# First expert tile built on chip by a one-hot matmul, with the start of the expert loop re-ordered around the last router group

A Trainium2 kernel in raw Bass, reviewed for correctness before it was run.

## The reference

~~~python
import numpy as np
import jax
import jax.numpy as jnp
def _softmax(x, axis=-1):
    return jax.nn.softmax(x, axis=axis)
def _gelu(x):
    return jax.nn.gelu(x, approximate=True)
def _silu(x):
    return jax.nn.silu(x)
def _sigmoid(x):
    return jax.nn.sigmoid(x)
def _layernorm(x, axis=-1, eps=1e-05):
    m = jnp.mean(x, axis=axis, keepdims=True)
    v = jnp.var(x, axis=axis, keepdims=True)
    return (x - m) / jnp.sqrt(v + eps)
def _scatter_add(tgt, idx, src, axis=0):
    return tgt.at[idx].add(src)
def _segment_sum(src, seg, n):
    return jax.ops.segment_sum(src, seg, n)
kernel_name = 'mk_xattn_ffn_d1_seqx_r8_110481'
def setup_inputs(seed: int=0):
    np.random.seed(seed)
    _w = jnp.asarray
    def _rec_inputs():
        import jax
        import jax.numpy as jnp
        _rk = jax.random.key(seed)
        x = -0.0005207 + 1.001 * jax.random.normal(jax.random.fold_in(_rk, 1), (2, 512, 128), jnp.float32)
        _lenS = 512 - jax.random.randint(jax.random.fold_in(_rk, 7), (2,), 0, max(1, 512 // 4) + 1, jnp.int32)
        _lenS2 = 77 - jax.random.randint(jax.random.fold_in(_rk, 8), (2,), 0, max(1, 77 // 4) + 1, jnp.int32)
        _ctx_1024P = jax.random.normal(jax.random.fold_in(_rk, 11), (2, 16, 128), jnp.float32)
        _ctx_1024c = jax.random.dirichlet(jax.random.fold_in(_rk, 511), 0.3 * jnp.ones((16,), jnp.float32), (2, 77))
        _ctx_1024t = jnp.einsum('bsk,bkd->bsd', _ctx_1024c, _ctx_1024P)
        _ctx_1024t = _ctx_1024t * jax.lax.rsqrt(jnp.mean(jnp.square(_ctx_1024t)) + 1e-12) * 0.953939
        ctx_1024 = 4.13588e-05 + 0.999923 * (_ctx_1024t + 0.3 * jax.random.normal(jax.random.fold_in(_rk, 611), (2, 77, 128), jnp.float32))
        return (x, ctx_1024)
    x, ctx_1024 = _rec_inputs()
    def _L0_xattn_setup():
        import jax, jax.numpy as jnp
        import numpy as np
        DIM = 128
        DIM_CTX = 128
        DIM_HEAD = 64
        HEADS = 16
        INNER = DIM_HEAD * HEADS
        EPS = 1e-05
        def _split_heads(t):
            b, n, _ = t.shape
            return t.reshape(b, n, HEADS, DIM_HEAD).transpose(0, 2, 1, 3)
        key = jax.random.key(seed)
        ks = jax.random.split(key, 6)
        b, n, m = (2, 128, 512)
        x = jax.random.normal(ks[0], (b, n, DIM), dtype=jnp.float32)
        context = jax.random.normal(ks[1], (b, m, DIM_CTX), dtype=jnp.float32)
        W_q = jax.random.normal(ks[2], (DIM, INNER), dtype=jnp.float32) * DIM ** (-0.5)
        W_kv = jax.random.normal(ks[3], (DIM_CTX, 2 * INNER), dtype=jnp.float32) * DIM_CTX ** (-0.5)
        W_out = jax.random.normal(ks[4], (INNER, DIM), dtype=jnp.float32) * INNER ** (-0.5)
        ln_gamma = jnp.ones((DIM,), dtype=jnp.float32)
        ln_beta = jnp.zeros((DIM,), dtype=jnp.float32)
        return {'x': x, 'context': context, 'W_q': W_q, 'W_kv': W_kv, 'W_out': W_out, 'ln_gamma': ln_gamma, 'ln_beta': ln_beta}
    _L0_xattn_all = _L0_xattn_setup()
    _L0_xattn_in = {k: v for k, v in _L0_xattn_all.items() if k in ('W_q', 'W_kv', 'W_out', 'ln_gamma', 'ln_beta')}
    del _L0_xattn_all
    def _L0_ffn_setup():
        import jax, jax.numpy as jnp
        import numpy as np
        D_MODEL = 128
        D_FF = 512
        NUM_EXPERTS = 8
        TOP_K = 2
        key = jax.random.key(seed)
        ks = jax.random.split(key, 9)
        s = 0.02
        x = jax.random.normal(ks[0], (2, 256, D_MODEL), dtype=jnp.float32)
        Wg = jax.random.normal(ks[1], (D_MODEL, NUM_EXPERTS), dtype=jnp.float32) * s
        bg = jnp.zeros((NUM_EXPERTS,), dtype=jnp.float32)
        W1 = jax.random.normal(ks[2], (NUM_EXPERTS, D_MODEL, D_FF), dtype=jnp.float32) * s
        b1 = jnp.zeros((NUM_EXPERTS, D_FF), dtype=jnp.float32)
        W3 = jax.random.normal(ks[3], (NUM_EXPERTS, D_MODEL, D_FF), dtype=jnp.float32) * s
        b3 = jnp.zeros((NUM_EXPERTS, D_FF), dtype=jnp.float32)
        W2 = jax.random.normal(ks[4], (NUM_EXPERTS, D_FF, D_MODEL), dtype=jnp.float32) * s
        b2 = jnp.zeros((NUM_EXPERTS, D_MODEL), dtype=jnp.float32)
        return {'x': x, 'Wg': Wg, 'bg': bg, 'W1': W1, 'b1': b1, 'W3': W3, 'b3': b3, 'W2': W2, 'b2': b2}
    _L0_ffn_all = _L0_ffn_setup()
    _L0_ffn_in = {k: v for k, v in _L0_ffn_all.items() if k in ('Wg', 'bg', 'W1', 'b1', 'W3', 'b3', 'W2', 'b2')}
    del _L0_ffn_all
    return {'x': x, 'ctx_1024': ctx_1024, 'L0_xattn_W_q': _L0_xattn_in['W_q'], 'L0_xattn_W_kv': _L0_xattn_in['W_kv'], 'L0_xattn_W_out': _L0_xattn_in['W_out'], 'L0_xattn_ln_gamma': _L0_xattn_in['ln_gamma'], 'L0_xattn_ln_beta': _L0_xattn_in['ln_beta'], 'L0_ffn_Wg': _L0_ffn_in['Wg'], 'L0_ffn_bg': _L0_ffn_in['bg'], 'L0_ffn_W1': _L0_ffn_in['W1'], 'L0_ffn_b1': _L0_ffn_in['b1'], 'L0_ffn_W3': _L0_ffn_in['W3'], 'L0_ffn_b3': _L0_ffn_in['b3'], 'L0_ffn_W2': _L0_ffn_in['W2'], 'L0_ffn_b2': _L0_ffn_in['b2']}
def reference(x, ctx_1024, L0_xattn_W_q, L0_xattn_W_kv, L0_xattn_W_out, L0_xattn_ln_gamma, L0_xattn_ln_beta, L0_ffn_Wg, L0_ffn_bg, L0_ffn_W1, L0_ffn_b1, L0_ffn_W3, L0_ffn_b3, L0_ffn_W2, L0_ffn_b2):
    import jax
    import jax.numpy as jnp
    def _L0_xattn_ref(x, context, W_q, W_kv, W_out, ln_gamma, ln_beta):
        import jax, jax.numpy as jnp
        import numpy as np
        DIM = 128
        DIM_CTX = 128
        DIM_HEAD = 64
        HEADS = 16
        INNER = DIM_HEAD * HEADS
        EPS = 1e-05
        def _split_heads(t):
            b, n, _ = t.shape
            return t.reshape(b, n, HEADS, DIM_HEAD).transpose(0, 2, 1, 3)
        scale = DIM_HEAD ** (-0.5)
        mu = jnp.mean(x, axis=-1, keepdims=True)
        var = jnp.mean(jnp.square(x - mu), axis=-1, keepdims=True)
        xn = (x - mu) * jax.lax.rsqrt(var + EPS) * ln_gamma + ln_beta
        q = _split_heads(xn @ W_q) * scale
        kv = context @ W_kv
        k, v = jnp.split(kv, 2, axis=-1)
        k = _split_heads(k)
        v = _split_heads(v)
        sim = jnp.einsum('bhid,bhjd->bhij', q, k)
        attn = jax.nn.softmax(sim, axis=-1)
        out = jnp.einsum('bhij,bhjd->bhid', attn, v)
        b_, h_, n_, d_ = out.shape
        out = out.transpose(0, 2, 1, 3).reshape(b_, n_, h_ * d_)
        return out @ W_out
    def _L0_ffn_ref(x, Wg, bg, W1, b1, W3, b3, W2, b2):
        import jax, jax.numpy as jnp
        import numpy as np
        D_MODEL = 128
        D_FF = 512
        NUM_EXPERTS = 8
        TOP_K = 2
        logits = x @ Wg + bg
        probs = jax.nn.softmax(logits, axis=-1)
        top_v, top_i = jax.lax.top_k(probs, TOP_K)
        top_v = top_v / (top_v.sum(axis=-1, keepdims=True) + 1e-06)
        onehot = jax.nn.one_hot(top_i, NUM_EXPERTS, dtype=x.dtype)
        combine = jnp.einsum('bsk,bske->bse', top_v, onehot)
        out = jnp.zeros_like(x)
        for e in range(NUM_EXPERTS):
            h = jax.nn.silu(x @ W1[e] + b1[e]) * (x @ W3[e] + b3[e])
            out = out + combine[..., e:e + 1] * (h @ W2[e] + b2[e])
        return out
    x = x + _L0_xattn_ref(_layernorm(x, axis=-1), ctx_1024, L0_xattn_W_q, L0_xattn_W_kv, L0_xattn_W_out, L0_xattn_ln_gamma, L0_xattn_ln_beta)
    x = x + _L0_ffn_ref(_layernorm(x, axis=-1), L0_ffn_Wg, L0_ffn_bg, L0_ffn_W1, L0_ffn_b1, L0_ffn_W3, L0_ffn_b3, L0_ffn_W2, L0_ffn_b2)
    return x
_drawn_inputs = setup_inputs
def setup_inputs(seed=0):
    import zlib
    import numpy as np
    out = dict(_drawn_inputs(seed))
    spreads = {'L0_xattn_ln_gamma': (1.0, 0.2),
     'L0_xattn_ln_beta': (0.0, 0.285),
     'L0_ffn_bg': (0.0, 0.1),
     'L0_ffn_b1': (0.0, 0.8),
     'L0_ffn_b3': (0.0, 0.8),
     'L0_ffn_b2': (0.0, 0.517)}
    factors = {'L0_ffn_W1': 7.125, 'L0_ffn_W3': 7.068, 'L0_ffn_W2': 6.473}
    for name, (base, spread) in spreads.items():
        noise = np.random.default_rng([zlib.crc32(name.encode()), seed]).standard_normal(out[name].shape)
        drawn = base * np.exp(spread * noise) if base else spread * noise
        out[name] = jnp.asarray(drawn.astype(out[name].dtype))
    for name, factor in factors.items():
        out[name] = (out[name] * factor).astype(out[name].dtype)
    return out
~~~

## The kernel before

This version passed the check below.

Parts that the change does not touch are left out, as marked.

~~~python
from contextlib import ExitStack
import concourse.bass as bass
from concourse import mybir
F32 = mybir.dt.float32
F32R = mybir.dt.float32r
F16 = mybir.dt.float16
I32 = mybir.dt.int32
U32 = mybir.dt.uint32
ALU = mybir.AluOpType
ACT = mybir.ActivationFunctionType
AX = mybir.AxisListType
P = 128
BANK = 512
EPS = 1e-5
HALF_ROOT = -0.5
ROUND_128 = 1.5 * 2.0 ** 30
def build(nc, x, ctx_in, w_q, w_kv, w_out, gamma, beta, w_g, b_g, w_1, b_1, w_3, b_3, w_2, b_2, out):
    B, S, D = x.shape
    M = ctx_in.shape[1]
    INNER = w_q.shape[1]
    DH = 64
    H = INNER // DH
    PAIRS = H // 2
    E = w_1.shape[0]
    FF = w_1.shape[2]
    FC = FF // P
    T = B * S // P
    TB = S // P
    HM = H * M
    CH = -(-HM // P)
    N = B * S
    SCALE = DH ** -0.5
    assert D == P and TB * P == BANK and E == 8
    ctx = ExitStack()
    with ctx:
        def sb(name, shape, dt=F32):
            return ctx.enter_context(nc.sbuf_tensor(name, shape, dt))
        def sem(name):
            return ctx.enter_context(nc.semaphore(name))
        psum = ctx.enter_context(nc.psum_tensor("psum", [P, 8, BANK], F32))
        NT = (2 * N - E) // P + E
        K = 2
        PAD_ROW = N
        ROWS = 2 * N + P
        FIRST = 6
        FULL = -(-(K * FIRST * P - E * (P - 1)) // P)
# ... lines 47 to 66 left out
        VECS = 2
# ... lines 68 to 71 left out
        BR = E * FC
# ... lines 73 to 86 left out
        NP_ = 4
# ... lines 88 to 113 left out
        floor_i = sb("floor_i", [P, T, K], I32)
        q_of = sb("q_of", [P, T, K], F16)
        val = sb("val", [P, T, K])
        perm = sb("perm", [P, T * K, P], F16)
# ... lines 118 to 120 left out
        wg_c = sb("wg_c", [P, E])
        shift = sb("shift", [P, T])
        blocks = sb("blocks", [P, E])
        low_blocks = sb("low_blocks", [P, E, E])
        bounds = sb("bounds", [P, 2, E])
        pair_bounds = sb("pair_bounds", [P, FIRST * K, 2, E])
        pair_bound = sb("pair_bound", [P, FIRST * K, 2])
        start_1 = sb("start_1", [P, FIRST * K])
        hit_1 = sb("hit_1", [P, FIRST * K, FULL], F16)
        ended_1 = sb("ended_1", [1, FULL, E])
        room_left = sb("room_left", [P, E])
        taken_e = sb("taken_e", [P, E])
        taken_r = sb("taken_r", [P, E])
        pair_taken = sb("pair_taken", [P, FIRST * K, E])
        taken_of = sb("taken_of", [P, FIRST * K])
        gone = sb("gone", [P, FIRST * K])
        floor_2 = sb("floor_2", [P, T * K])
        base = sb("base", [P, E])
        based = sb("based", [P, T, K, E])
        start_of = sb("start_of", [P, T, K])
        tile_hit = sb("tile_hit", [P, T * K, NT - FULL], F16)
        idx = sb("idx", [P, NT], U32)
        unused = sb("unused", [P, NT - FULL])
# ... lines 144 to 153 left out
        WR = 4
# ... lines 155 to 157 left out
        xf_dram = nc.dram_tensor("xf_scratch", [ROWS, P], F32, kind="Internal")
        y_dram = nc.dram_tensor("y_scratch", [ROWS + NT * P, P], F32, kind="Internal")
        GR = 16
        YR = 6
# ... lines 162 to 164 left out
        XR = 3
# ... lines 166 to 189 left out
        st_free = sem("st_free")
        x2_ok = sem("x2_ok")
        G = len(groups)
        y_own = sem("y_own")
        mean_mm = sem("mean_mm")
        wg_ok = sem("wg_ok")
        shift_r = sem("shift_r")
        xf_ok = sem("xf_ok")
        hit_1_ok = sem("hit_1_ok")
        idx_1_mm = sem("idx_1_mm")
        idx_1_ok = sem("idx_1_ok")
        eid_1_ok = sem("eid_1_ok")
        xft_mm = sem("xft_mm")
        xft_ok = sem("xft_ok")
        lg_mm = sem("lg_mm")
        sel_ok = sem("sel_ok")
        rk_mm = sem("rk_mm")
        rk_read = sem("rk_read")
        perm_ok = sem("perm_ok")
        hit_ok = sem("hit_ok")
        idx_mm = sem("idx_mm")
        idx_ok = sem("idx_ok")
        eid_ok = sem("eid_ok")
# ... lines 213 to 235 left out
        PER = BANK // (B * M)
# ... lines 237 to 247 left out
        PB = 8
# ... lines 249 to 251 left out
        EARLY_VO = 2
        LEAD = 4
        LAG_T = 3
        halves = [range(0, TB), range(TB, T)]
        norms = [*halves, *groups]
        TWICE = len(halves)
        normed_by = [sum(len(g) for g in norms[:n + 1]) for n in range(len(norms))]
        Y_OWN = {T - 3: 3, T - 2: 4}
# ... lines 260 to 268 left out
        OWN = {("voT", 4): 3, ("voT", 5): 4}
        LATE = {("pT", TB, 0): 7, ("pT", TB, 1): 6, ("pT", TB, 2): 2, ("pT", TB + 1, 0): 4, ("pT", TB + 1, 1): 5, ("pT", TB + 1, 2): 0,
# ... lines 271 to 273 left out
        for key in stage:
            bank_of[key] = OWN.get(key, LATE.get(key, rotation[0]))
            if key not in OWN and key not in LATE:
                rotation.reverse()
            before[key] = next((k for k in stage[:slot[key]][::-1] if bank_of[k] == bank_of[key]), None)
        XT_AT = [psum[:, 3, :], psum[:, 3, :], psum[:, 6, :]]
        LG_AT = [psum[:, 1, 0:TB * E], psum[:, 1, 2 * P:2 * P + (FIRST - TB) * E],
                 psum[:, 1, 2 * P + (FIRST - TB) * E:2 * P + (T - TB) * E]]
        MEAN_AT = psum[:, 1, P:P + E]
        BIAS_AT = psum[:, 1, 3 * P:3 * P + 2 * BR]
        Y_AT = [psum[:, 7, 0:P], psum[:, 4, 0:P]]
        RANK_BANK = 5
        TOTALS = [psum[:, RANK_BANK, (T + n) * E:(T + n + 1) * E] for n in range(2)]
        FIRST_AT = psum[:, Y_OWN[T - 3], 0:FULL]
        OTHER_AT = psum[:, RANK_BANK, 2 * P:2 * P + NT - FULL]
        def y_bank(t):
            return psum[:, Y_OWN[t], 0:P] if t in Y_OWN else stage_bank(("y", t))[:, 0:P]
        OUT_PARTS = [slice(0, 2), slice(2, 4), slice(4, 6), slice(6, 8)]
        assert T == 8
        def stage_bank(key):
            return psum[:, bank_of[key], :]
        def rows(c):
            return min(P, HM - c * P)
        block = ctx.enter_context(nc.Block())
        @block.sync
        def _(sp):
# ... lines 300 to 328 left out
            for n, g in enumerate(groups):
                if n == 2:
                    sp.wait_ge(eid_1_ok, 1)
                    for j in range(WR):
                        expert_weights(j)
                sp.wait_ge(xf_ok, g.stop)
                if n == 2:
                    sp.wait_ge(zero_st, 16 * K * len(g))
                for k in range(K):
                    row = k * (N + P) + g.start * P
                    sp.dma_start(xf_dram[row:row + len(g) * P, :].rearrange("(t p) d -> p t d", p=P),
                                 xf[:, g.start:g.stop, :]).then_inc(xf_st[n // 2], 16)
            for j in range(WR, NT):
                if j == FULL:
# ... lines 343 to 352 left out
            for n, tiles in enumerate(OUT_PARTS):
                sp.wait_ge(o_ok, tiles.stop)
                sp.dma_start(out_v[:, tiles, :], xn[:, tiles, :]).then_inc(stored, 16)
            sp.wait_ge(stored, 16 * len(OUT_PARTS))
        @block.gpsimd
        def _(pool):
            pool.memset(ident[:, :], 0.0).then_inc(ident_z, 1)
            pool.wait_ge(ident_z, 1)
            pool.affine_select(out=ident[:, :], in_=ident[:, :], compare_op=ALU.not_equal, fill=1.0,
# ... lines 362 to 389 left out
            def rstd_step(n):
                tiles = slice(norms[n].start, norms[n].stop)
                pool.wait_ge(ln_mv, normed_by[n])
                if n < TWICE:
                    pool.tensor_scalar(rstd[:, tiles], mv[:, tiles, 1], 1.0 + EPS, EPS * EPS, ALU.mult, ALU.add).then_inc(ln_pool, 1)
                else:
                    pool.tensor_scalar(rstd[:, tiles], mv[:, tiles, 1], EPS, None, ALU.add).then_inc(ln_pool, 1)
                pool.wait_ge(ln_pool, 2 * n + 1)
                pool.tensor_tensor(rstd[:, tiles], rstd[:, tiles], neg_half[:, tiles], ALU.pow).then_inc(ln_pool, 1)
# ... lines 399 to 405 left out
            for t in range(T):
# ... lines 407 to 411 left out
                pool.tensor_tensor(prob[:, t % NP_, :].rearrange("p (h m) -> p h m", h=H),
                                   prob[:, t % NP_, :].rearrange("p (h m) -> p h m", h=H),
                                   rowsum[:, t, :].rearrange("p (h o) -> p h o", o=1).broadcast_to([P, H, M]),
                                   ALU.mult).then_inc(s_norm, 1)
                if t == 0:
                    second = slice(TB, T)
                    pool.wait_ge(st_free, slot[("xnT", 2)] + 1)
                    pool.tensor_scalar(xn_hi[:, second, :], xnT[:, second, :], 1.0, 1.0, ALU.mult, ALU.mult).then_inc(xn_split, 1)
                    pool.wait_ge(xn_split, 1)
                    pool.tensor_tensor(xn_lo[:, second, :], xnT[:, second, :], xn_hi[:, second, :].bitcast(F32),
                                       ALU.subtract).then_inc(xn_ok[2], 1)
            for n in range(TWICE + 1, TWICE + G - 1):
                rstd_step(n)
            def gather(j):
                if j == 0:
                    pool.wait_ge(idx_1_ok, 1)
                    pool.wait_ge(xf_st[0], 16 * (1 + K * 2))
                elif j == FULL:
                    pool.wait_ge(idx_ok, 1)
                    pool.wait_ge(xf_st[1], 16 * K)
                if j >= GR:
                    pool.wait_ge(xt_mm, j - GR + 1)
                pool.indirect_dma_start(xg[:, j % GR, :], None, xf_dram[:, :],
                                        bass.IndirectOffsetOnAxis(ap=idx[:, j:j + 1], axis=0)).then_inc(xg_ok[j % GR], 16)
            def scatter(j):
                pool.wait_ge(y_ok, j + 1)
                if j == FULL:
                    pool.wait_ge(row_ok, 1)
                rows_of = idx if j < FULL else out_row
                pool.indirect_dma_start(y_dram[:, :], bass.IndirectOffsetOnAxis(ap=rows_of[:, j:j + 1], axis=0),
                                        y_sb[:, j % YR, :], None).then_inc(y_st[j % YR], 16)
            AHEAD = 8
            for j in range(AHEAD):
                if j == 2:
                    rstd_step(TWICE + G - 1)
                gather(j)
            for j in range(NT):
                if j + AHEAD < NT:
                    gather(j + AHEAD)
                scatter(j)
        @block.scalar
        def _(act):
# ... lines 454 to 483 left out
            def empty_stage(key, dst, src):
                act.wait_ge(st_mm, slot[key] + 1)
                act.activation(dst, src, ACT.Copy).then_inc(st_free, 1)
            def empty_x2T(n):
                g = groups[n]
                act.wait_ge(xft_mm, n + 1)
                act.activation(xfT[:, 0:len(g) * P], XT_AT[n][:, 0:len(g) * P], ACT.Copy).then_inc(xft_ok, 1)
            def normed(n):
                g = groups[n]
                act.wait_ge(shift_r, n + 1)
                for t in g:
                    act.activation(xf[:, t, :], x2[:, t, :], ACT.Identity, scale=rstd[:, t:t + 1],
                                   bias=shift[:, t:t + 1]).then_inc(xf_ok, 1)
            def exps(t):
                act.wait_ge(s_sub, t + 1)
# ... lines 499 to 503 left out
            for i, (par, g) in enumerate(h_groups):
                act.wait_ge(st_mm, slot[("voT", i)] + 1)
                act.activation(head_cols(voT, par, g), bank_heads(stage_bank(("voT", i)), g), ACT.Copy).then_inc(st_free, 1)
                if i == 1:
                    exps(1)
# ... lines 509 to 539 left out
            empty_pT(TB + 1)
            empty_x2T(0)
            empty_y(TB)
            act.preload_act_table(ACT.Silu)
            normed(0)
            empty_pT(TB + 2)
            empty_x2T(1)
            empty_pT(TB + 3)
            normed(1)
            empty_x2T(2)
            normed(2)
            def expert_xT(j):
                act.wait_ge(xt_mm, j + 1)
                if j >= XR:
                    act.wait_ge(lin_mm, j - XR + 1)
                act.activation(xt[:, j % XR, :], psum[:, 6, 0:P], ACT.Copy).then_inc(xt_ok, 1)
            def gate_silu(j):
                if j == FULL:
                    act.wait_ge(eid_ok, 1)
                expert = act.value_load(eid[0:1, j:j + 1], min_val=0, max_val=E - 1)
                act.wait_ge(gate_mm, j + 1)
                if j >= 2:
                    act.wait_ge(h_ok, FC * (j - 1))
                for c in range(FC):
                    act.activation(silu[:, j % 2, c, :], psum[:, 2 * (j % 2), c * P:(c + 1) * P], ACT.Silu,
                                   bias=bias_col[:, 0, bass.ds(expert, 1), c]).then_inc(silu_ok, 1)
            expert_xT(0)
            expert_xT(1)
            act.wait_ge(eid_1_ok, 1)
            for j in range(NT):
                gate_silu(j)
                if j + 2 < NT:
                    expert_xT(j + 2)
            act.wait_ge(shift_ok, 1)
            act.activation(expo[:, :, :], shifted[:, :, :], ACT.Exp).then_inc(expo_ok, 1)
        @block.vector
        def _(dve):
            def copy_bank(n, kind, i):
                bank = psum[:, n % PB, :]
                dve.wait_ge(pre_mm, n + 1)
                par, g = h_groups[i]
                dve.wait_ge(pre_act, empties(n, "a"))
                dve.scalar_tensor_tensor(
                    out=head_cols(g_lo, par, g), in0=bank_heads(bank, g), scalar=SCALE,
                    in1=head_cols(g_hi, par, g).bitcast(F32), op0=ALU.mult, op1=ALU.subtract).then_inc(pre_dve, 1)
            stat = [0]
            def ln_stats(src, tiles):
# ... lines 587 to 592 left out
            def ln_apply(n, src, dst):
                dve.wait_ge(ln_pool, 2 * n + 2)
                for t in norms[n]:
                    dve.tensor_scalar(dst[:, t, :], src[:, t, :], mv[:, t, 0:1], rstd[:, t:t + 1],
                                      ALU.subtract, ALU.mult).then_inc(ln_out, 1)
            dve.wait_ge(ld["x0"], 16)
            ln_stats(x_sb, halves[0])
# ... lines 600 to 643 left out
            def late_stats(t):
                dve.wait_ge(x2_ok, t + 1)
                ln_stats(x2, [t])
            def add_direct(t):
                dve.wait_ge(*((y_own, t - T + 4) if t in Y_OWN else (st_mm, slot[("y", t)] + 1)))
                dve.tensor_tensor(x2[:, t, :], x_sb[:, t, :], y_bank(t), ALU.add).then_inc(x2_ok, 1)
                late_stats(t)
            def shifts(n):
                tiles = slice(groups[n].start, groups[n].stop)
                dve.wait_ge(ln_pool, 2 * (TWICE + n) + 2)
                dve.scalar_tensor_tensor(out=shift[:, tiles], in0=mv[:, tiles, 0], scalar=-1.0, in1=rstd[:, tiles],
                                         op0=ALU.mult, op1=ALU.mult).then_inc(shift_r, 1)
            def top_two(n):
                g = groups[n]
# ... lines 658 to 674 left out
            def ranks(n):
                g = groups[n]
                dve.wait_ge(rk_mm, n + 1)
                dve.tensor_tensor(ranked[:, g.start:g.stop, :, :], mask[:, g.start:g.stop, :, :],
                                  psum[:, RANK_BANK, g.start * E:g.stop * E].rearrange("p (t o e) -> p t o e", o=1, e=E)
                                  .broadcast_to([P, len(g), K, E]), ALU.mult).then_inc(rk_read, 1)
            def blocks_of(n):
                g = groups[n]
# ... lines 683 to 688 left out
                link(dve.tensor_tensor(val[:, g.start:g.stop, :], row_of[:, g.start:g.stop, :], q_of[:, g.start:g.stop, :],
                                       ALU.subtract))
            def one_hots(n, g=None):
                last = g is None or g.stop == groups[n].stop
                g = groups[n] if g is None else g
# ... lines 694 to 711 left out
            def first_tiles():
                link(dve.tensor_tensor(pair_bounds[:, :, :, :],
                                       masks[:, 0:PAIRS_1, :].rearrange("p n (o e) -> p n o e", o=1).broadcast_to([P, PAIRS_1, 2, E]),
                                       bounds[:, :, :].rearrange("p (o m) e -> p o m e", o=1).broadcast_to([P, PAIRS_1, 2, E]),
                                       ALU.mult))
                link(dve.tensor_reduce(pair_bound[:, :, :], pair_bounds[:, :, :, :], AX.X, ALU.add))
                link(dve.tensor_tensor(start_1[:, :], pair_bound[:, :, 0], floors[:, 0:PAIRS_1], ALU.add))
                link(dve.tensor_tensor(start_1[:, :], start_1[:, :], pair_bound[:, :, 1], ALU.min))
                link(dve.tensor_tensor(hit_1[:, :, :],
                                       iota_j[:, 0:FULL].rearrange("p (o j) -> p o j", o=1).broadcast_to([P, PAIRS_1, FULL]),
                                       start_1[:, :].rearrange("p (n o) -> p n o", o=1).broadcast_to([P, PAIRS_1, FULL]),
                                       ALU.is_equal))
                dve.tensor_tensor(hit_1[:, :, :], hit_1[:, :, :],
                                  vals[:, 0:PAIRS_1].rearrange("p (n o) -> p n o", o=1).broadcast_to([P, PAIRS_1, FULL]),
                                  ALU.mult).then_inc(hit_1_ok, 1)
            def first_experts():
                link(dve.tensor_tensor(ended_1[:, :, :], iota_j[0:1, 0:FULL].rearrange("p (j o) -> p j o", o=1).broadcast_to([1, FULL, E]),
                                       bounds[0:1, 1, :].rearrange("p (o e) -> p o e", o=1).broadcast_to([1, FULL, E]), ALU.is_gt))
                link(dve.tensor_reduce(eid_f[:, 0:FULL], ended_1[:, :, :], AX.X, ALU.add))
                dve.tensor_scalar(eid[:, 0:FULL], eid_f[:, 0:FULL], float(E - 1), None, ALU.min).then_inc(eid_1_ok, 1)
            def taken_blocks():
                link(dve.tensor_scalar(room_left[:, :], bounds[:, 0, :], -1.0, float(FULL * P), ALU.mult, ALU.add))
                link(dve.scalar_tensor_tensor(out=taken_e[:, :], in0=room_left[:, :], scalar=0.0, in1=blocks[:, :],
                                              op0=ALU.max, op1=ALU.min))
                link(dve.tensor_scalar(taken_r[:, :], taken_e[:, :], ROUND_128, None, ALU.add))
                link(dve.tensor_scalar(low_pad[:, :, E], taken_e[:, :], -1.0, float(FULL * P), ALU.mult, ALU.add))
                link(dve.tensor_tensor(pair_taken[:, :, :], masks[:, 0:PAIRS_1, :], over_pairs(taken_e[:, :], PAIRS_1), ALU.mult))
                link(dve.tensor_reduce(taken_of[:, :], pair_taken[:, :, :], AX.X, ALU.add))
                link(dve.tensor_tensor(gone[:, :], floors[:, 0:PAIRS_1], taken_of[:, :], ALU.is_lt))
                link(dve.scalar_tensor_tensor(out=floor_2[:, 0:PAIRS_1], in0=gone[:, :], scalar=float(2 * NT * P),
                                              in1=floors[:, 0:PAIRS_1], op0=ALU.mult, op1=ALU.add))
            def other_tiles():
                link(dve.tensor_copy(floor_2[:, PAIRS_1:T * K], floors[:, PAIRS_1:T * K]))
                link(dve.scalar_tensor_tensor(out=padded[:, :], in0=TOTALS[1], scalar=ROUND_128, in1=taken_r[:, :],
# ... lines 746 to 756 left out
                dve.tensor_tensor(tile_hit[:, :, :], tile_hit[:, :, :],
                                  vals.rearrange("p (n o) -> p n o", o=1).broadcast_to([P, T * K, NT - FULL]),
                                  ALU.mult).then_inc(hit_ok, 1)
            def other_experts():
                link(dve.tensor_tensor(end_e[:, :], base[0:1, :], padded[0:1, :], ALU.add))
                link(dve.tensor_tensor(end_e[:, :], end_e[:, :], taken_e[0:1, :], ALU.add))
                link(dve.tensor_tensor(ended[:, :, :], iota_j[0:1, FULL:NT].rearrange("p (j o) -> p j o", o=1).broadcast_to([1, NT - FULL, E]),
                                       end_e[:, :].rearrange("p (o e) -> p o e", o=1).broadcast_to([1, NT - FULL, E]), ALU.is_ge))
                link(dve.tensor_reduce(eid_f[:, FULL:NT], ended[:, :, :], AX.X, ALU.add))
                dve.tensor_scalar(eid[:, FULL:NT], eid_f[:, FULL:NT], float(E - 1), None, ALU.min).then_inc(eid_ok, 1)
            def other_rows():
                dve.wait_ge(idx_mm, 1)
                dve.tensor_scalar(idx[:, FULL:NT], OTHER_AT, row_base[:, 0:1], None, ALU.add).then_inc(idx_ok, 1)
                link(dve.scalar_tensor_tensor(out=unused[:, :], in0=OTHER_AT, scalar=0.0, in1=iota_pad[:, FULL:NT],
                                              op0=ALU.is_equal, op1=ALU.mult))
# ... lines 772 to 781 left out
            late_stats(4)
            add_direct(5)
            ranks(0)
            blocks_of(0)
            one_hots(0, range(0, TB // 2))
            shifts(1)
            top_two(1)
            one_hots(0, range(TB // 2, TB))
            ranks(1)
            full_blocks()
            first_experts()
            blocks_of(1)
            one_hots(1)
            first_tiles()
            add_direct(6)
            dve.wait_ge(idx_1_mm, 1)
            dve.tensor_scalar(idx[:, 0:FULL], FIRST_AT, row_base[:, 0:1], None, ALU.add).then_inc(idx_1_ok, 1)
            add_direct(7)
            taken_blocks()
            shifts(2)
            top_two(2)
            ranks(2)
            blocks_of(2)
            other_tiles()
            dve.wait_ge(eid_1_ok, 1)
            dve.wait_ge(ld["bias"], 16)
            expert = {}
            def gated(j):
                if j == FULL:
                    dve.wait_ge(eid_ok, 1)
                expert[j] = dve.value_load(eid[0:1, j:j + 1], min_val=0, max_val=E - 1)
                dve.wait_ge(lin_mm, j + 1)
                if j >= 2:
                    dve.wait_ge(y_mm, j - 1)
                for c in range(FC):
                    dve.wait_ge(silu_ok, FC * j + c + 1)
                    dve.scalar_tensor_tensor(out=hT[:, j % 2, c, :], in0=psum[:, 2 * (j % 2) + 1, c * P:(c + 1) * P],
                                             scalar=bias_col[:, 1, bass.ds(expert[j], 1), c], in1=silu[:, j % 2, c, :],
                                             op0=ALU.add, op1=ALU.mult).then_inc(h_ok, 1)
            def bias_down(j):
                dve.wait_ge(y_mm, j + 1)
                if j >= YR:
                    dve.wait_ge(y_st[j % YR], 16 * (j // YR))
                dve.tensor_tensor(y_sb[:, j % YR, :], Y_AT[j % 2],
                                  b2[:, bass.ds(expert[j], 1), :].rearrange("p e d -> p (e d)"), ALU.add).then_inc(y_ok, 1)
            def gates():
                dve.wait_ge(expo_ok, 1)
                link(dve.tensor_reduce(zsum[:, :], expo[:, :, :], AX.X, ALU.add))
                link(dve.tensor_tensor(den[:, :], expo[:, :, 0], expo[:, :, 1], ALU.add))
                link(dve.scalar_tensor_tensor(out=den[:, :], in0=zsum[:, :], scalar=1e-6, in1=den[:, :], op0=ALU.mult, op1=ALU.add))
                link(dve.reciprocal(den[:, :], den[:, :]))
                link(dve.tensor_tensor(gate_w[:, :, :], expo[:, :, 0:K],
                                       den[:, :].rearrange("p (t o) -> p t o", o=1).broadcast_to([P, T, K]), ALU.mult))
            for j in range(NT + 1):
                if j < NT:
                    gated(j)
                if j == 0:
                    one_hots(2)
                if j >= 1 and j != 1:
                    bias_down(j - 1)
                if j == 0:
                    other_experts()
                elif j == 1:
                    other_rows()
                    bias_down(0)
                elif j == FULL:
                    dve.tensor_tensor(shifted[:, :, :], top_v[:, :, :], top_v[:, :, 0:1].broadcast_to([P, T, E]),
                                      ALU.subtract).then_inc(shift_ok, 1)
            gates()
            for t in range(T):
                if t % TB == 0:
                    dve.wait_ge(back[t // TB], 16 * K)
                dve.scalar_tensor_tensor(out=x2[:, t, :], in0=y_back[:, 0, t, :], scalar=gate_w[:, t, 0:1], in1=x2[:, t, :],
                                         op0=ALU.mult, op1=ALU.add).then_inc(half_sum, 1)
                dve.wait_ge(half_sum, t + 1)
                dve.scalar_tensor_tensor(out=xn[:, t, :], in0=y_back[:, 1, t, :], scalar=gate_w[:, t, 1:2], in1=x2[:, t, :],
                                         op0=ALU.mult, op1=ALU.add).then_inc(o_ok, 1)
        @block.tensor
        def _(pe):
# ... lines 861 to 864 left out
            def open_pre(n):
                if n >= PB:
                    for who, s in (("a", pre_act), ("d", pre_dve)):
                        if who in emptied_by[plan[n - PB][0]]:
                            pe.wait_ge(s, empties(n - PB, who))
                return psum[:, n % PB, :]
            def both_parities(banks, g, done, left, right):
# ... lines 872 to 876 left out
                                        start=True, stop=True)
                        if k == len(g) - 1:
                            ins.then_inc(done, 1)
            def tokens_T(n, bank):
                pe.wait_ge(ln_out, xn_tiles[n].stop)
                for k, t in enumerate(xn_tiles[n]):
                    ins = pe.transpose(bank[:, k * P:(k + 1) * P], xn[:, t, :], ident[:, :])
                return ins
            pe.wait_ge(ident_ok, 1)
            def warm_up(n):
                for k in range(n):
                    pe.transpose(psum[:, PB - 1, 0:P], ident[:, :], ident[:, :])
            warm_up(10)
            for n, (kind, i) in enumerate(plan):
                if kind == "g":
                    par, g = h_groups[i]
                    pe.wait_ge(pre_act, empties(place[("wqT", (g.stop - 1) // 4)], "a"))
                    if par == 0:
                        both_parities([open_pre(n), open_pre(n + 1)], g, pre_mm, wqT, kT)
                    continue
                bank = open_pre(n)
                if kind == "ctxT":
                    pe.wait_ge(ld["ctx"], 16)
                    for b in range(B):
                        ins = pe.transpose(bank[:, b * M:(b + 1) * M], ctx_sb[:, b, :], ident[0:M, 0:M])
                    ins.then_inc(pre_mm, 1)
                    warm_up(5)
                    continue
                elif kind == "vecs":
                    pe.wait_ge(ld["vecs"], 16 * VECS)
                    ins = pe.transpose(bank[:, 0:VECS], vec_rows[:, :], ident[0:VECS, 0:VECS])
                elif kind == "wqT":
                    if i == 0:
                        pe.wait_ge(ld["wq"], 16)
                    for k in range(4):
                        pair = 4 * i + k
                        ins = pe.transpose(bank[:, k * P:(k + 1) * P], wq_sb[:, pair * P:(pair + 1) * P], ident[:, :])
                elif kind == "xnT":
                    ins = tokens_T(i, bank)
                else:
                    if i == 0:
                        pe.wait_ge(ld["wk"], 16)
# ... lines 919 to 935 left out
            def open_stage(key):
                if key in LATE and bank_of[key] < 6:
                    pe.wait_ge(s_sub, T if bank_of[key] >= 3 else T - 1)
                if key in OWN:
                    pe.wait_ge(s_sub, 2)
# ... lines 941 to 977 left out
            def router_means():
# ... lines 979 to 982 left out
                pe.wait_ge(ld["brows"], 32)
                pe.transpose(BIAS_AT, bias_rows[:, :], ident[0:2 * BR, 0:2 * BR]).then_inc(mean_mm, 1)
            def tokens_x2T(n):
                g = groups[n]
# ... lines 987 to 993 left out
                ins.then_inc(xft_mm, 1)
            def logits(n):
                g = groups[n]
                pe.wait_ge(wg_ok, 2)
# ... lines 998 to 1001 left out
                ins.then_inc(lg_mm, 1)
            def count_ranks(n):
                g = groups[n]
                pe.wait_ge(sel_ok, n + 1)
# ... lines 1006 to 1011 left out
                for t in g:
                    pe.matmul(psum[:, RANK_BANK, (t + 1) * E:(T + 2) * E].rearrange("p (s e) -> p s e", e=E), ones[:, :],
                              sel[:, t:t + 1, :].broadcast_to([P, T + 1 - t, E]), start=False, stop=False, skip_group_check=True)
                    ins = pe.matmul(psum[:, RANK_BANK, t * E:(t + 1) * E], before_me[:, :], sel[:, t, :],
                                    start=False, stop=True, skip_group_check=True)
                ins.then_inc(rk_mm, 1)
            def slot_rows(pairs, hits, at, ready, done):
                pe.wait_ge(ready, 1)
                for n in range(pairs):
                    t, k = n // K, n % K
                    if k == 0 and t in (0, FIRST):
                        pe.wait_ge(perm_ok, 2 if t == 0 else 3)
                    ins = pe.matmul(at, perm[:, n, :], hits[:, n, :],
                                    start=(n == 0), stop=(n == pairs - 1))
                ins.then_inc(done, 1)
            expert = {}
            def expert_xT(j):
                pe.wait_ge(xg_ok[j % GR], 16 * (j // GR + 1))
                if j >= 1:
                    pe.wait_ge(xt_ok, j)
                pe.transpose(psum[:, 6, 0:P], xg[:, j % GR, :], ident[:, :]).then_inc(xt_mm, 1)
            def up(j):
                if j == FULL:
                    pe.wait_ge(eid_ok, 1)
                expert[j] = pe.value_load(eid[0:1, j:j + 1], min_val=0, max_val=E - 1)
                pe.wait_ge(xt_ok, j + 1)
                pe.wait_ge(w_ok[j % WR], 32 * (j // WR + 1))
                for a, (freed, done) in enumerate(((silu_ok, gate_mm), (h_ok, lin_mm))):
                    if j >= 2:
                        pe.wait_ge(freed, FC * (j - 1))
                    for c in range(FC):
                        ins = pe.matmul(psum[:, 2 * (j % 2) + a, c * P:(c + 1) * P],
                                        w13[:, j % WR, a, c * P:(c + 1) * P],
                                        xt[:, j % XR, :], start=True, stop=True)
                    ins.then_inc(done, 1)
            def down(j):
                if j >= 2:
                    pe.wait_ge(y_ok, j - 1)
                for c in range(FC):
                    pe.wait_ge(h_ok, FC * j + c + 1)
                    ins = pe.matmul(Y_AT[j % 2], hT[:, j % 2, c, :],
                                    w2[:, bass.ds(expert[j], 1), c, :].rearrange("p e d -> p (e d)"),
                                    start=(c == 0), stop=(c == FC - 1))
                ins.then_inc(y_mm, 1)
            for i in range(len(vo_groups)):
# ... lines 1057 to 1075 left out
            def attend(t, bank, chunks):
# ... lines 1077 to 1081 left out
                if chunks.stop == CH:
                    ins.then_inc(y_own if t in Y_OWN else st_mm, 1)
            for t in range(TB):
                for i in range(len(pt_groups)):
# ... lines 1086 to 1101 left out
            for i in range(len(pt_groups)):
                prob_T(TB + 2, i)
            count_ranks(0)
            tokens_x2T(1)
            for i in range(len(pt_groups) - 1):
                prob_T(TB + 3, i)
            logits(1)
            prob_T(TB + 3, len(pt_groups) - 1)
            bank = open_y(TB + 2)
            attend(TB + 2, bank, range(CH // 2))
            count_ranks(1)
            attend(TB + 2, bank, range(CH // 2, CH))
            attend(TB + 3, open_y(TB + 3), range(CH))
            slot_rows(FIRST * K, hit_1, FIRST_AT, hit_1_ok, idx_1_mm)
            tokens_x2T(2)
            logits(2)
            count_ranks(2)
            pe.wait_ge(ld["experts"], 16 * E)
            pe.wait_ge(eid_1_ok, 1)
            expert_xT(0)
            expert_xT(1)
            for j in range(NT + 1):
                if j < NT:
                    up(j)
                if j + 2 < NT:
                    expert_xT(j + 2)
                if j == 1:
                    slot_rows(T * K, tile_hit, OTHER_AT, hit_ok, idx_mm)
                if j >= 1:
                    down(j - 1)
_INS = ['x', 'ctx_1024', 'L0_xattn_W_q', 'L0_xattn_W_kv', 'L0_xattn_W_out', 'L0_xattn_ln_gamma', 'L0_xattn_ln_beta',
        'L0_ffn_Wg', 'L0_ffn_bg', 'L0_ffn_W1', 'L0_ffn_b1', 'L0_ffn_W3', 'L0_ffn_b3', 'L0_ffn_W2', 'L0_ffn_b2']
_OUTS = [((2, 512, 128), 'float32')]
def kernel(**inputs):
    import numpy as _np
    import concourse.bacc as _bacc
    from concourse import mybir as _mybir
    from concourse.bass_utils import run_bass_kernel_spmd as _run
    nc = _bacc.Bacc("TRN2", target_bir_lowering=False, num_devices=1)
    arrays, args = {}, []
    for name in _INS:
        a = _np.ascontiguousarray(inputs[name])
        arrays[f"in_{name}_dram"] = a
        args.append(nc.dram_tensor(f"in_{name}_dram", a.shape, _mybir.dt.from_np(a.dtype), kind="ExternalInput").ap())
    for i, (shape, dtype) in enumerate(_OUTS):
        dt = _mybir.dt.from_np(_np.dtype(dtype))
        args.append(nc.dram_tensor(f"out_{i}_dram", shape, dt, kind="ExternalOutput").ap())
# ... lines 1149 to 1153 left out
~~~

## The change

Expert tile 0 no longer goes through the indirect gather. A one-hot matrix built from the slot positions is multiplied with the normalised tokens still in SBUF, which yields the transposed tile directly in PSUM. The first expert's gate and linear matmuls can then start before the last token group is routed. That group's logits, ranks and slot computation are woven between the first expert steps, and extra warm-up transposes keep TensorE busy.

~~~diff
--- before.py
+++ after.py
@@ -126,8 +126,11 @@
         pair_bounds = sb("pair_bounds", [P, FIRST * K, 2, E])
         pair_bound = sb("pair_bound", [P, FIRST * K, 2])
         start_1 = sb("start_1", [P, FIRST * K])
         hit_1 = sb("hit_1", [P, FIRST * K, FULL], F16)
+        key_of = sb("key_of", [P, FIRST, K])
+        key_in = sb("key_in", [P, FIRST])
+        own_hot = xn[:, 0:FIRST, :]
         ended_1 = sb("ended_1", [1, FULL, E])
         room_left = sb("room_left", [P, E])
         taken_e = sb("taken_e", [P, E])
         taken_r = sb("taken_r", [P, E])
@@ -195,8 +198,9 @@
         wg_ok = sem("wg_ok")
         shift_r = sem("shift_r")
         xf_ok = sem("xf_ok")
         hit_1_ok = sem("hit_1_ok")
+        own_ok = sem("own_ok")
         idx_1_mm = sem("idx_1_mm")
         idx_1_ok = sem("idx_1_ok")
         eid_1_ok = sem("eid_1_ok")
         xft_mm = sem("xft_mm")
@@ -282,8 +286,10 @@
         MEAN_AT = psum[:, 1, P:P + E]
         BIAS_AT = psum[:, 1, 3 * P:3 * P + 2 * BR]
         Y_AT = [psum[:, 7, 0:P], psum[:, 4, 0:P]]
         RANK_BANK = 5
+        WARM = 2
+        DIRECT_AT = psum[:, 7, 0:P]
         TOTALS = [psum[:, RANK_BANK, (T + n) * E:(T + n + 1) * E] for n in range(2)]
         FIRST_AT = psum[:, Y_OWN[T - 3], 0:FULL]
         OTHER_AT = psum[:, RANK_BANK, 2 * P:2 * P + NT - FULL]
         def y_bank(t):
@@ -422,9 +428,9 @@
                                        ALU.subtract).then_inc(xn_ok[2], 1)
             for n in range(TWICE + 1, TWICE + G - 1):
                 rstd_step(n)
             def gather(j):
-                if j == 0:
+                if j == 1:
                     pool.wait_ge(idx_1_ok, 1)
                     pool.wait_ge(xf_st[0], 16 * (1 + K * 2))
                 elif j == FULL:
                     pool.wait_ge(idx_ok, 1)
@@ -440,9 +446,9 @@
                 rows_of = idx if j < FULL else out_row
                 pool.indirect_dma_start(y_dram[:, :], bass.IndirectOffsetOnAxis(ap=rows_of[:, j:j + 1], axis=0),
                                         y_sb[:, j % YR, :], None).then_inc(y_st[j % YR], 16)
             AHEAD = 8
-            for j in range(AHEAD):
+            for j in range(1, AHEAD):
                 if j == 2:
                     rstd_step(TWICE + G - 1)
                 gather(j)
             for j in range(NT):
@@ -545,15 +551,13 @@
             empty_pT(TB + 2)
             empty_x2T(1)
             empty_pT(TB + 3)
             normed(1)
-            empty_x2T(2)
-            normed(2)
             def expert_xT(j):
                 act.wait_ge(xt_mm, j + 1)
                 if j >= XR:
                     act.wait_ge(lin_mm, j - XR + 1)
-                act.activation(xt[:, j % XR, :], psum[:, 6, 0:P], ACT.Copy).then_inc(xt_ok, 1)
+                act.activation(xt[:, j % XR, :], DIRECT_AT if j == 0 else psum[:, 6, 0:P], ACT.Copy).then_inc(xt_ok, 1)
             def gate_silu(j):
                 if j == FULL:
                     act.wait_ge(eid_ok, 1)
                 expert = act.value_load(eid[0:1, j:j + 1], min_val=0, max_val=E - 1)
@@ -563,11 +567,18 @@
                 for c in range(FC):
                     act.activation(silu[:, j % 2, c, :], psum[:, 2 * (j % 2), c * P:(c + 1) * P], ACT.Silu,
                                    bias=bias_col[:, 0, bass.ds(expert, 1), c]).then_inc(silu_ok, 1)
             expert_xT(0)
+            empty_x2T(2)
+            act.wait_ge(eid_1_ok, 1)
+            gate_silu(0)
+            normed(2)
             expert_xT(1)
-            act.wait_ge(eid_1_ok, 1)
-            for j in range(NT):
+            gate_silu(1)
+            expert_xT(2)
+            for j in range(2, NT):
+                if j + 1 < NT and j == 2:
+                    expert_xT(j + 1)
                 gate_silu(j)
                 if j + 2 < NT:
                     expert_xT(j + 2)
             act.wait_ge(shift_ok, 1)
@@ -720,11 +731,20 @@
                 link(dve.tensor_tensor(hit_1[:, :, :],
                                        iota_j[:, 0:FULL].rearrange("p (o j) -> p o j", o=1).broadcast_to([P, PAIRS_1, FULL]),
                                        start_1[:, :].rearrange("p (n o) -> p n o", o=1).broadcast_to([P, PAIRS_1, FULL]),
                                        ALU.is_equal))
+                link(dve.scalar_tensor_tensor(out=key_of[:, :, :].rearrange("p t k -> p (t k)"),
+                                              in0=q_of[:, 0:FIRST, :].rearrange("p t k -> p (t k)"), scalar=1.0,
+                                              in1=hit_1[:, :, 0], op0=ALU.add, op1=ALU.mult))
                 dve.tensor_tensor(hit_1[:, :, :], hit_1[:, :, :],
                                   vals[:, 0:PAIRS_1].rearrange("p (n o) -> p n o", o=1).broadcast_to([P, PAIRS_1, FULL]),
                                   ALU.mult).then_inc(hit_1_ok, 1)
+                link(dve.scalar_tensor_tensor(out=key_in[:, :], in0=key_of[:, :, 0], scalar=-1.0, in1=key_of[:, :, 1],
+                                              op0=ALU.add, op1=ALU.add))
+            def first_one_hots():
+                dve.tensor_tensor(own_hot, iota_q[:, :].rearrange("p (o q) -> p o q", o=1).broadcast_to([P, FIRST, P]),
+                                  key_in[:, :].rearrange("p (t o) -> p t o", o=1).broadcast_to([P, FIRST, P]),
+                                  ALU.is_equal).then_inc(own_ok, 1)
             def first_experts():
                 link(dve.tensor_tensor(ended_1[:, :, :], iota_j[0:1, 0:FULL].rearrange("p (j o) -> p j o", o=1).broadcast_to([1, FULL, E]),
                                        bounds[0:1, 1, :].rearrange("p (o e) -> p o e", o=1).broadcast_to([1, FULL, E]), ALU.is_gt))
                 link(dve.tensor_reduce(eid_f[:, 0:FULL], ended_1[:, :, :], AX.X, ALU.add))
@@ -792,18 +812,18 @@
             first_experts()
             blocks_of(1)
             one_hots(1)
             first_tiles()
-            add_direct(6)
             dve.wait_ge(idx_1_mm, 1)
             dve.tensor_scalar(idx[:, 0:FULL], FIRST_AT, row_base[:, 0:1], None, ALU.add).then_inc(idx_1_ok, 1)
+            first_one_hots()
+            add_direct(6)
             add_direct(7)
             taken_blocks()
             shifts(2)
             top_two(2)
             ranks(2)
             blocks_of(2)
-            other_tiles()
             dve.wait_ge(eid_1_ok, 1)
             dve.wait_ge(ld["bias"], 16)
             expert = {}
             def gated(j):
@@ -831,21 +851,20 @@
                 link(dve.scalar_tensor_tensor(out=den[:, :], in0=zsum[:, :], scalar=1e-6, in1=den[:, :], op0=ALU.mult, op1=ALU.add))
                 link(dve.reciprocal(den[:, :], den[:, :]))
                 link(dve.tensor_tensor(gate_w[:, :, :], expo[:, :, 0:K],
                                        den[:, :].rearrange("p (t o) -> p t o", o=1).broadcast_to([P, T, K]), ALU.mult))
-            for j in range(NT + 1):
+            gated(0)
+            other_tiles()
+            one_hots(2)
+            gated(1)
+            other_rows()
+            other_experts()
+            bias_down(0)
+            for j in range(2, NT + 1):
                 if j < NT:
                     gated(j)
-                if j == 0:
-                    one_hots(2)
-                if j >= 1 and j != 1:
-                    bias_down(j - 1)
-                if j == 0:
-                    other_experts()
-                elif j == 1:
-                    other_rows()
-                    bias_down(0)
-                elif j == FULL:
+                bias_down(j - 1)
+                if j == FULL:
                     dve.tensor_tensor(shifted[:, :, :], top_v[:, :, :], top_v[:, :, 0:1].broadcast_to([P, T, E]),
                                       ALU.subtract).then_inc(shift_ok, 1)
             gates()
             for t in range(T):
@@ -882,11 +901,11 @@
                 for k, t in enumerate(xn_tiles[n]):
                     ins = pe.transpose(bank[:, k * P:(k + 1) * P], xn[:, t, :], ident[:, :])
                 return ins
             pe.wait_ge(ident_ok, 1)
-            def warm_up(n):
+            def warm_up(n, bank=PB - 1):
                 for k in range(n):
-                    pe.transpose(psum[:, PB - 1, 0:P], ident[:, :], ident[:, :])
+                    pe.transpose(psum[:, bank, 0:P], ident[:, :], ident[:, :])
             warm_up(10)
             for n, (kind, i) in enumerate(plan):
                 if kind == "g":
                     par, g = h_groups[i]
@@ -899,9 +918,9 @@
                     pe.wait_ge(ld["ctx"], 16)
                     for b in range(B):
                         ins = pe.transpose(bank[:, b * M:(b + 1) * M], ctx_sb[:, b, :], ident[0:M, 0:M])
                     ins.then_inc(pre_mm, 1)
-                    warm_up(5)
+                    warm_up(16)
                     continue
                 elif kind == "vecs":
                     pe.wait_ge(ld["vecs"], 16 * VECS)
                     ins = pe.transpose(bank[:, 0:VECS], vec_rows[:, :], ident[0:VECS, 0:VECS])
@@ -1024,14 +1043,20 @@
                     ins = pe.matmul(at, perm[:, n, :], hits[:, n, :],
                                     start=(n == 0), stop=(n == pairs - 1))
                 ins.then_inc(done, 1)
             expert = {}
+            def direct_xT():
+                pe.wait_ge(own_ok, 1)
+                pe.wait_ge(xf_ok, FIRST)
+                for t in range(FIRST):
+                    ins = pe.matmul(DIRECT_AT, xf[:, t, :], own_hot[:, t, :], start=(t == 0), stop=(t == FIRST - 1))
+                ins.then_inc(xt_mm, 1)
             def expert_xT(j):
-                pe.wait_ge(xg_ok[j % GR], 16 * (j // GR + 1))
+                pe.wait_ge(xg_ok[j % GR], 16 * (j // GR + (0 if j % GR == 0 else 1)))
                 if j >= 1:
                     pe.wait_ge(xt_ok, j)
                 pe.transpose(psum[:, 6, 0:P], xg[:, j % GR, :], ident[:, :]).then_inc(xt_mm, 1)
-            def up(j):
+            def up(j, between=None):
                 if j == FULL:
                     pe.wait_ge(eid_ok, 1)
                 expert[j] = pe.value_load(eid[0:1, j:j + 1], min_val=0, max_val=E - 1)
                 pe.wait_ge(xt_ok, j + 1)
@@ -1043,8 +1068,10 @@
                         ins = pe.matmul(psum[:, 2 * (j % 2) + a, c * P:(c + 1) * P],
                                         w13[:, j % WR, a, c * P:(c + 1) * P],
                                         xt[:, j % XR, :], start=True, stop=True)
                     ins.then_inc(done, 1)
+                    if a == 0 and between is not None:
+                        between()
             def down(j):
                 if j >= 2:
                     pe.wait_ge(y_ok, j - 1)
                 for c in range(FC):
@@ -1111,25 +1138,33 @@
             attend(TB + 2, bank, range(CH // 2))
             count_ranks(1)
             attend(TB + 2, bank, range(CH // 2, CH))
             attend(TB + 3, open_y(TB + 3), range(CH))
+            warm_up(9, WARM)
             slot_rows(FIRST * K, hit_1, FIRST_AT, hit_1_ok, idx_1_mm)
+            warm_up(8, WARM)
+            direct_xT()
             tokens_x2T(2)
-            logits(2)
-            count_ranks(2)
             pe.wait_ge(ld["experts"], 16 * E)
             pe.wait_ge(eid_1_ok, 1)
-            expert_xT(0)
+            up(0, lambda: logits(2))
+            warm_up(4, WARM)
             expert_xT(1)
-            for j in range(NT + 1):
+            count_ranks(2)
+            up(1)
+            expert_xT(2)
+            down(0)
+            expert_xT(3)
+            up(2)
+            expert_xT(4)
+            slot_rows(T * K, tile_hit, OTHER_AT, hit_ok, idx_mm)
+            down(1)
+            for j in range(3, NT + 1):
                 if j < NT:
                     up(j)
                 if j + 2 < NT:
                     expert_xT(j + 2)
-                if j == 1:
-                    slot_rows(T * K, tile_hit, OTHER_AT, hit_ok, idx_mm)
-                if j >= 1:
-                    down(j - 1)
+                down(j - 1)
 _INS = ['x', 'ctx_1024', 'L0_xattn_W_q', 'L0_xattn_W_kv', 'L0_xattn_W_out', 'L0_xattn_ln_gamma', 'L0_xattn_ln_beta',
         'L0_ffn_Wg', 'L0_ffn_bg', 'L0_ffn_W1', 'L0_ffn_b1', 'L0_ffn_W3', 'L0_ffn_b3', 'L0_ffn_W2', 'L0_ffn_b2']
 _OUTS = [((2, 512, 128), 'float32')]
 def kernel(**inputs):
~~~

## The check

The check is the build for the chip, then a run in the instruction-level simulator with its race detector on. The run must end, and the outputs must be finite and agree with the reference within bounds. The ways it can end:

A. it passes
B. a data race: two accesses to the same memory (SBUF, PSUM or DRAM) that nothing orders, a PSUM bank conflict among them
C. a semaphore race: a wait that different increments can meet, or an increment or clear that is not ordered with a wait and can change what the wait sees
D. deadlock or hang: instructions wait on each other for ever, whether the build finds the cycle, the simulator stops, or the run times out
E. NaN or inf turns up in an output or on the way
F. wrong values: finite, but they differ from the reference by more than the check allows
G. a read of memory that was never written or still holds another tile's data, or an access out of bounds
H. the build refuses the kernel: no space, an operand or instruction that the hardware rules do not allow, or a check of the builder such as low-precision accumulation
I. the chip stops the program with an error

## The review, before the run

**Bank 1 in `up(0, lambda: logits(2))` (least trust).**
- `LG_AT[2]` is not touched by the change. It is `psum[:, 1, 2 * P + (FIRST - TB) * E:2 * P + (T - TB) * E]`, that is bank 1, columns 272 to 287.
- `up(j)` writes `psum[:, 2 * (j % 2) + a, c * P:(c + 1) * P]`. For j = 0, a = 0 fills bank 0 and a = 1 fills bank 1, columns 0 to 511. Chunk c = 2 covers columns 256 to 383, which include the logits.
- The new hook `if a == 0 and between is not None: between()` runs `logits(2)` after the gate matmuls and immediately before the a = 1 matmuls.
- Between `ins.then_inc(lg_mm, 1)` and the first a = 1 matmul the only possible wait is `if j >= 2: pe.wait_ge(freed, ...)`, which is skipped at j = 0.
- VectorE reads those logits in `top_two(2)`, which can start only once the third `lg_mm` increment has arrived. Nothing makes TensorE wait for that read.
- Before the change, `count_ranks(2)` with `pe.wait_ge(sel_ok, n + 1)` stood between `logits(2)` and `up(0)`, so the read was ordered. It now comes after `up(0)`.
- The VectorE read and the TensorE write hit the same bytes unordered. Even chunk c = 0 shares the bank and partitions; the Trainium skill's PSUM page calls that simultaneous access a collision, whichever columns are touched. If the write wins, tokens of tiles 6 and 7 are routed on linear activations.

**Bank 7 in `direct_xT` (second doubt).** It waits on `own_ok` and `xf_ok >= 6`. VectorE raises `own_ok` before `add_direct(7)`. If the rotation places `("y", 7)` in bank 7, this is a second race of the same kind. The rotation lines are not shown. The later reuse as `Y_AT[0]` is safe: `down(0)` follows `up(0)`, which waits `xt_ok >= 1`, so ACT has read `DIRECT_AT`.

**Checked and found safe.**
- `own_hot` aliases `xn[:, 0:6, :]`. The early transposes of `xn` precede the attention results that VectorE has already waited for. The final writes to `xn` come after `lin_mm` and `y_mm`.
- `xf_ok`: `normed(0)` and `normed(1)` give 4 + 2 = 6, matching `FIRST`.
- `xt_mm`: `direct_xT` supplies increment 1, so tile j still waits for j + 1. `gather(16)` still waits for 1.
- `xg_ok[0]`: gather 0 is gone, so gather 16 gives 16. The wait is 16 * (1 + 0) = 16. NT = 23, so slot 0 has no further use.
- Gather waits: the `idx_1_ok` and `xf_st[0]` waits moved to j = 1, the first gather issued.
- `gate_silu(0)`: it needs only `gate_mm` 1, raised before `logits(2)`. `empty_x2T(2)` precedes it on ACT, so `xft_ok` 3 is reachable.
- `normed(2)`: it needs `shift_r` 3. VectorE gets there through `rstd_step` on Pool at j = 2, before the FULL gather that waits on `idx_ok`.
- `sp`: the weights are issued after `eid_1_ok` and before the wait for `xf_ok` 8, so `up(0)` is not blocked.
- PE `expert_xT(4)`: it needs `xt_ok` 4. ACT emits `expert_xT(3)` before `gate_silu(2)`, and that needs `xt_mm` 4 and `lin_mm` 1.
- `other_rows`: it waits for `idx_mm`. PE reaches `slot_rows` after `up(2)` without needing `bias_down(0)`. No cycle found.
- Warm-up in bank 2: the transposes follow `attend(TB + 3)`, after the probability transposes were consumed. `up(1)` is later on the same engine.
- Bank 5: `OTHER_AT` opens after `hit_ok`, so VectorE has finished reading ranks and totals.

**Numerics.** `key_in` is q when one of the token's pairs lies in tile 0, otherwise -1. Tile 0 belongs to one expert, so both pairs cannot hit. The values are small integers, exact in F16. `link` orders the `key_of` read before `hit_1` is scaled in place.

Chances: A 5%, B 83%, C 2%, D 3%, E 1%, F 4%, G 1%, H 1%, I 0%.

Forecast: B.

## The result

The version failed with a data race.

~~~text
PsumBankConflict: PSUM bank conflict (core 0): DVE READ(psum) and the earlier PE WRITE(psum) both use PSUM bank 1, partitions 0-31, and nothing orders them: the earlier instruction is PE instruction #419 and engine DVE is only synchronized with PE instructions through #415. Two engines may not access one 2048-byte PSUM bank within the same 32-partition quadrant at the same time, reads included and whether or not their bytes overlap (here partitions 0-127 on PE and 0-127 on DVE): the bank is one single-ported RAM per partition and the hardware does not arbitrate. On trn2 the NEFF runs to completion and NRT reports TRAINIUM_NC_ERROR_TYPE_PSUM_COLLISION (NRT_EXEC_COMPLETED_WITH_ERR, code 1004), a colliding read can return corrupted data and a colliding Activation or DVE write is mostly dropped; measured for every pairing of a PE write, an Activation read or write and a DVE read or write in one block, clean across quadrants and across banks. Order the two with a semaphore wait, or put them on different banks. (neuron-cc's scheduler fences such pairs, in a pass concourse does not run; Tile serializes the accesses to each PSUM bank.)
Prior Instruction I-4061 :  PE Matmult out=[dt.float32@psum_set+896:[[4096, 128], [1, 128]]] in=[dt.float32@probT_set+1024:[[2560, 128], [1, 128]], dt.float32@w13_set+896:[[4096, 128], [1, 128]]] start_tensor_calc=True stop_tensor_calc=True tile_size=(128, 128) tile_position=(0, 0)  update:S[lin_mm]++1
Current Instruction I-2143 : DVE TensorScalarPtr wait:S[lg_mm]>=3 out=[dt.float32@lg_set+48:[[64, 128], [1, 8]]] in=[dt.float32@psum_set+784:[[4096, 128], [1, 8]], dt.float32@rstd_set+6:[[8, 128], [1, 1]], dt.float32@bg_sb_set:[[8, 128], [1, 8]]] op0=AluOpType.mult reverse0=False op1=AluOpType.add reverse1=False apply_transpose=False is_tensor_scalar_addr=False is_scalar_tensor_tensor=True is_tensor_tensor_scan=False negate_second_output=False 
~~~

## The repair

A later version passed the same check. Against the failing version:

~~~diff
--- before.py
+++ after.py
@@ -276,19 +276,19 @@
                 ("pT", TB + 3, 0): 7, ("pT", TB + 3, 1): 6, ("pT", TB + 3, 2): 2, ("y", TB + 3): 0}
         bank_of, before, rotation = {}, {}, [7, 6]
         for key in stage:
             bank_of[key] = OWN.get(key, LATE.get(key, rotation[0]))
             if key not in OWN and key not in LATE:
                 rotation.reverse()
             before[key] = next((k for k in stage[:slot[key]][::-1] if bank_of[k] == bank_of[key]), None)
         XT_AT = [psum[:, 3, :], psum[:, 3, :], psum[:, 6, :]]
         LG_AT = [psum[:, 1, 0:TB * E], psum[:, 1, 2 * P:2 * P + (FIRST - TB) * E],
-                 psum[:, 1, 2 * P + (FIRST - TB) * E:2 * P + (T - TB) * E]]
+                 psum[:, 4, 0:(T - FIRST) * E]]
         MEAN_AT = psum[:, 1, P:P + E]
         BIAS_AT = psum[:, 1, 3 * P:3 * P + 2 * BR]
         Y_AT = [psum[:, 7, 0:P], psum[:, 4, 0:P]]
         RANK_BANK = 5
         WARM = 2
         DIRECT_AT = psum[:, 7, 0:P]
         TOTALS = [psum[:, RANK_BANK, (T + n) * E:(T + n + 1) * E] for n in range(2)]
         FIRST_AT = psum[:, Y_OWN[T - 3], 0:FULL]
         OTHER_AT = psum[:, RANK_BANK, 2 * P:2 * P + NT - FULL]
~~~

## Why

**The two instructions.** The tool's "Current Instruction" reads `psum_set+784` on VectorE. A bank is 512 words, so 784 is bank 1, column 272. Its output is `lg_set+48`, and 48 / E = 6, so this is the read of tile 6's logits, the first tile of `groups[2]`, in `top_two(2)`. It carries `wait:S[lg_mm]>=3`.

The "Prior Instruction" writes `psum_set+896`, which is bank 1, columns 384 to 511. Its second input is `w13_set+896`, that is weight slot 0, a = 1 (512), c = 3 (384), and it updates `lin_mm`. It is the last linear matmul of an `up(j)`. The call whose linear matmuls come directly after `logits(2)` is `up(0)`.

**How they collide.** The unchanged line `psum[:, 1, 2 * P + (FIRST - TB) * E:2 * P + (T - TB) * E]` puts the third group's logits in bank 1, columns 272 to 287. `up(0)` puts a = 0 in bank 0 and a = 1 in bank 1.

The change calls `up(0, lambda: logits(2))`, and the hook `if a == 0 and between is not None: between()` runs `logits(2)` between the two halves. On TensorE the order becomes the gate matmuls, `logits(2)` with its `lg_mm` increment, then the four linear matmuls. The only wait in between would be under `if j >= 2`, which does not apply at j = 0.

VectorE is released by `lg_mm` at 3, which covers TensorE only up to the end of `logits(2)`. The tool says VectorE is synchronized through #415 and the writer is #419. The gap of four matches the four linear matmuls c = 0 to 3, counting matmuls only.

In the earlier version `count_ranks(2)`, with `pe.wait_ge(sel_ok, n + 1)`, stood between `logits(2)` and the first `up`. That wait made TensorE hold until VectorE had finished selecting. The change moved `count_ranks(2)` behind `up(0)` and left the logits where they were.

**More than a shared bank.** The reported matmul, c = 3, does not overlap columns 272 to 279. Chunk c = 2 writes columns 256 to 383 and covers all sixteen logits columns. The tool calls the c = 3 write the earlier one, and c = 2 precedes it on TensorE, so in that order the logits would already have been overwritten.

**The repair.** It is one line: `LG_AT[2]` becomes `psum[:, 4, 0:(T - FIRST) * E]`. The width stays 16 columns. It removes both the bank sharing and the overwrite, so it is a cure.

- `up(0)`, `up(1)` and `up(2)` use banks 0 to 3, so none of them touches bank 4.
- Bank 4 earlier held tile 6's attention result (`Y_OWN`). `add_direct(6)` reads it to make the x2 from which the third group's logits are computed, so the dataflow puts that read first. The exact waits are in lines left out.
- Bank 4 is next written by `down(1)` through `Y_AT[1]`. On TensorE that follows `count_ranks(2)`, which waits for the third `sel_ok`. `down(1)` also waits for `h_ok` from `gated(1)`, which VectorE issues after `top_two(2)`.

The repair has no other line, and the version with it passed. So the direct one-hot tile, the shifted gather counts and the new loop order could stay as they were.

**Not settled.** The run stopped at the conflict, so no run shows what the outputs would have been.

## On a chip

Yes, it can do harm: the Trainium skill's PSUM page says TensorE writing a bank and quadrant while VectorE reads it raises PSUM_COLLISION with status 1004 and can give the reader wrong data. By the code, even without simultaneous access, linear chunk c = 2 overwrites the logits columns, so a late read would route tiles 6 and 7 on expert activations. No chip run is shown.

## The review in hindsight

The review named the fault and the letter. The deciding step was turning both expressions into bank and column numbers: `LG_AT[2]` is "bank 1, columns 272 to 287", and "Chunk c = 2 covers columns 256 to 383". It then listed what could stand between the `lg_mm` increment and the first a = 1 matmul, and found only a wait skipped at j = 0. It also identified the moved `count_ranks(2)` as the wait that had ordered the pair before.

The tool reported exactly that pair, though through chunk c = 3, which shares only the bank.

The second doubt, that `("y", 7)` might sit in bank 7, was stated as open because the placement lines were left out. The repair's context shows `("y", TB + 3): 0`, which is tile 7 in bank 0, so that doubt falls away. The repaired version passed with the places it listed as safe unchanged.

## What to carry to other kernels

When work is moved earlier or woven into another step, list every wait that used to stand between a buffer's writer and its next overwriter, and check that each still does. Here a wait meant for rank counting also protected the logits in PSUM, and moving it exposed an allocation line nobody edited. Convert PSUM slices to bank and column numbers for both parties: a semaphore on the producer orders the reader after the write, but does not hold the next writer back. Different columns of one bank are not enough when two engines are involved.
